# A change to a kernel

A Trainium2 kernel in raw Bass. Each change is traced through the code before it is run; then its result is given, and at the end why.

## The inputs

From the reference program:

~~~python
kernel_name = 'mk_gnn_ffn_d1_gnn_r32_d41fe6'
~~~

The reference program's inputs, by name, type and shape:

~~~text
x: float32 [96, 1024]
src: int32 [1536]
dst: int32 [1536]
edge_type_5: int32 [1536]
L0_gnn_edge_type_weights: float32 [4]
L0_gnn_wq: float32 [1024, 1024]
L0_gnn_bq: float32 [1024]
L0_gnn_wk: float32 [1024, 1024]
L0_gnn_bk: float32 [1024]
L0_gnn_wv: float32 [1024, 1024]
L0_gnn_bv: float32 [1024]
L0_gnn_wiq: float32 [1024, 1024]
L0_gnn_biq: float32 [1024]
L0_gnn_wik: float32 [1024, 1024]
L0_gnn_bik: float32 [1024]
L0_gnn_wiv: float32 [1024, 1024]
L0_gnn_biv: float32 [1024]
L0_gnn_wo: float32 [1024, 1024]
L0_gnn_bo: float32 [1024]
L0_ffn_W1: float32 [8, 1024, 128]
L0_ffn_b1: float32 [8, 128]
L0_ffn_W2: float32 [8, 128, 1024]
L0_ffn_b2: float32 [8, 1024]
L0_ffn_Wr: float32 [1024, 8]
L0_ffn_br: float32 [8]
~~~

## The kernel

This version passes the check below. Parts that the changes do not touch are left out, as marked.

~~~python
from contextlib import ExitStack
import concourse.bass as bass
from concourse import mybir
ALU = mybir.AluOpType
ACT = mybir.ActivationFunctionType
F32 = mybir.dt.float32
F32R = mybir.dt.float32r
BF16 = mybir.dt.bfloat16
I32 = mybir.dt.int32
AX_X = mybir.AxisListType.X
P = 128
N = 96
D = 1024
KT = D // P
HEADS = 16
HD = D // HEADS
EDGES = 1536
EC = EDGES // P
EXPERTS = 8
TYPES = 4
EPS = 1e-5
SCALE = 1.0 / HD ** 0.5
ABSENT = -1.0e30
WQ, WK, WIQ, WIK, WV, WIV, WO, W1, W2 = range(9)
MATS = 9
STATIONARY = (WQ, WIQ, WIK)
HALF_FIRST = (WK, WV, WIV, W1)
PER = 2
HALF = D // 2
KG = KT // 2
CPM = 4
CHUNKS = MATS * CPM
ORDER = [(WQ, i) for i in range(CPM)]
ORDER += [(WK, 0), (WK, 1), (WIQ, 0), (WK, 2), (WK, 3), (WIQ, 1), (WV, 0), (WIK, 0), (WV, 1), (WIK, 1), (WIQ, 2), (WV, 2), (WIQ, 3), (WIK, 2), (WV, 3), (WIK, 3)]
ORDER += [(m, i) for m in (WIV, WO, W1, W2) for i in range(CPM)]
WHOLE = [c for c in range(CHUNKS) if ORDER[c][0] in STATIONARY]
SPLIT = [c for c in range(CHUNKS) if ORDER[c][0] not in STATIONARY]
DIGIT = 16
RING = 8
PARTS = 5
WARM = 8
WARM_2 = 4
WARM_LN = 10
WARM_XN = 4
ACC = 3
def gnn_ffn_kernel(nc, xT, x, weights, cols, edge_cols, edge_rows, type_weights, bo, b1, br, b2, out):
    ctx = ExitStack()
    with ctx:
        def sb(name, shape, dt=F32):
            return ctx.enter_context(nc.sbuf_tensor(name, shape, dt))
        def bank(name):
            return ctx.enter_context(nc.psum_tensor(name, [P, 512], F32))
        def sem(name):
            return ctx.enter_context(nc.semaphore(name))
# ... lines 55 to 60 left out
        q2 = sb("q2", [P, KT, N])
        k2 = sb("k2", [P, KT, N])
# ... lines 63 to 66 left out
        a_hi = sb("a_hi", [P, KT, N], F32R)
        a_lo = sb("a_lo", [P, KT, N], F32R)
        g_hi = sb("g_hi", [P, KT, N], F32R)
        g_lo = sb("g_lo", [P, KT, N], F32R)
        v2n = sb("v2n", [N, HEADS, HD])
        nat = v2n[:, :, :].rearrange("p h d -> p (h d)")
# ... lines 73 to 88 left out
        rstd_n = sb("rstd_n", [N, 2])
        rdiag = sb("rdiag", [N, N])
        cols_sb = sb("cols_sb", [P, 6 + EXPERTS, 8])
        bias = cols_sb[:, 0:6, :]
# ... lines 93 to 98 left out
        mhalf = sb("mhalf", [N, 1])
        ecol = sb("ecol", [P, 3, EC], I32)
        ecol_f = sb("ecol_f", [P, 3, EC])
        erow = probT[0:2, :, :, :].rearrange("p g h n -> p (g h n)").bitcast(I32)
        erow_b = v2n[0:2, :, :].rearrange("p h d -> p (h d)").bitcast(BF16)[:, 0:EDGES]
        key_w = sb("key_w", [2, P], BF16)
        key_w_i = sb("key_w_i", [2, P], I32)
        keys = prob[:, :, :, :].rearrange("p g h n -> p (g h n)")
        key_col = sb("key_col", [P, EC])
        weight_of_col = sb("weight_of_col", [P, EC])
        later = x1_all[:, 0:P]
        same = k2[:, :, :].rearrange("p t n -> p (t n)").bitcast(BF16)
        dup = sb("dup", [P, 2, EC])
        code = sb("code", [P, EC])
        iota_i = x1_all[:, P:P + N].bitcast(I32)
        iota_f = x1_all[:, P + N:P + 2 * N]
        src_hot = k2[:, :, :].rearrange("p t n -> p (t n)").bitcast(BF16)[:, 0:EC * N].rearrange("p (c n) -> p c n", c=EC)
        dst_hot = hid_all[:, :].bitcast(BF16)[:, 0:EC * N].rearrange("p (c n) -> p c n", c=EC)
        cell = sb("cell", [N, N])
        digit_i = sb("digit_i", [N, N], I32)
        cell_t = sb("cell_t", [N, N])
        mask = sb("mask", [N, N])
        tw = sb("tw", [N, 4, TYPES])
        smax = sb("smax", [N, 4, 4])
        ssum = sb("ssum", [N, 4, 4])
        sinv = sb("sinv", [N, 4, 4])
# ... lines 125 to 130 left out
        warm = b1_all[:, 0:256].bitcast(BF16)
        acc = [bank(f"acc{i}") for i in range(ACC)]
        aux = [bank(f"aux{i}") for i in range(4)]
        stat = bank("stat")
# ... lines 135 to 144 left out
        chunk_done = sem("chunk_done")
        evac = sem("evac")
# ... lines 147 to 157 left out
        rstd_n_ready = sem("rstd_n_ready")
# ... lines 159 to 166 left out
        keys_out = sem("keys_out")
        codes_ready = sem("codes_ready")
        src_ready = sem("src_ready")
        dst_ready = sem("dst_ready")
# ... lines 171 to 175 left out
        exped = sem("exped")
        prob_normed = sem("prob_normed")
        probT_done = sem("probT_done")
        probT_out = sem("probT_out")
        xc_hi = sem("xc_hi")
        xc_lo = sem("xc_lo")
        k_nat = sem("k_nat")
        kT_done = sem("kT_done")
        k_ready = sem("k_ready")
        v_nat = sem("v_nat")
        vT_done = sem("vT_done")
        v_ready = sem("v_ready")
        v_hi = sem("v_hi")
        v_lo = sem("v_lo")
        v2n_out = sem("v2n_out")
        heads_done = sem("heads_done")
        ao_ready = sem("ao_ready")
        ao_hi = sem("ao_hi")
        ao_lo = sem("ao_lo")
# ... lines 195 to 215 left out
        block = ctx.enter_context(nc.Block())
        def pair_of(t, p):
            return t[:, PER * p:PER * (p + 1), :]
        def quad(t, i):
            return t[:, KG * i:KG * (i + 1), :]
        def pair_psum(b):
            return b[:, 0:PER * N].rearrange("p (t n) -> p t n", t=PER)
        def cut(t, i):
            return t[:, HALF * i:HALF * (i + 1)]
        def quad_psum(b):
            return b[:, 0:KG * N].rearrange("p (t n) -> p t n", t=KG)
        nat_bank = {(WK, 0): stat, (WK, 1): aux[3], (WV, 0): stat, (WV, 1): stat, (WIV, 0): acc[0],
                    (WIV, 1): acc[1], (WO, 0): acc[2], (WO, 1): stat, (W1, 0): acc[0], (W1, 1): acc[1],
                    (W2, 0): acc[2], (W2, 1): stat}
        W2_QUARTERS = ((stat, 0, HALF // 2), (acc[0], HALF // 2, HALF))
        def chunk_of(c):
            m, i = ORDER[c]
            return (m, i % 2, i // 2) if m in HALF_FIRST else (m, i // 2, i % 2)
        def parts_of(c):
            return SPLIT.index(c) % PARTS
        def acc_of(c):
            return acc[WHOLE.index(c) % ACC]
        def landed(engine, c):
            engine.wait_ge(w_landed[c % RING], 16 * (c // RING + 1))
        @block.sync
        def _(sp):
            sp.dma_start(x_sb[:, :, :], xT).then_inc(x_landed, 16)
            for c in range(CHUNKS):
                if c >= RING:
                    old = c - RING
                    if old in SPLIT:
                        sp.wait_ge(lo_done, SPLIT.index(old) + 1)
                    else:
                        sp.wait_ge(chunk_done, old + 1)
# ... lines 250 to 256 left out
        def _(pool):
# ... lines 258 to 277 left out
            pool.wait_ge(var_out, 1)
            pool.tensor_tensor(rstd_n[:, 0:1], rscr_n[:, 0:1], mhalf[:, :], ALU.pow).then_inc(rstd_n_ready, 1)
            pool.wait_ge(codes_ready, 1)
            for c in range(EC):
# ... lines 282 to 284 left out
            pool.wait_ge(xn_landed, 32)
            pool.tensor_tensor(x1[:, :], x1[:, :], hid[:, :], ALU.add).then_inc(xb_ready, 1)
            pool.wait_ge(var_out, 2)
            pool.tensor_tensor(rstd_n[:, 1:2], rscr_n[:, 1:2], mhalf[:, :], ALU.pow).then_inc(rstd_n_ready, 1)
        @block.scalar
        def _(act):
            act.dma_start(cols_sb[:, :, :], cols).then_inc(cols_landed, 16)
            act.dma_start(ecol[:, :, :], edge_cols).then_inc(edges_landed, 16)
            act.dma_start(erow[:, :], edge_rows).then_inc(rows_landed, 16)
            act.dma_start(tw[:, 0, :], type_weights.to_broadcast([N, TYPES])).then_inc(small_landed, 16)
            act.dma_start(br_sb[:, :], br.to_broadcast([N, EXPERTS])).then_inc(small_landed, 16)
            act.wait_ge(centered, 2)
            act.activation(sq[:, :, :], xc[:, :, :], ACT.Square).then_inc(squared, 1)
            act.copy(g_hi[:, :, :], xc[:, :, :]).then_inc(xc_hi, 1)
            for i in range(3):
                act.wait_ge(keys_done, i + 1)
                act.copy(keys[:, 512 * i:512 * (i + 1)], aux[i][:, :]).then_inc(keys_out, 1)
            def split_hi(c):
                landed(act, c)
                if SPLIT.index(c) >= PARTS:
                    act.wait_ge(chunk_done, SPLIT[SPLIT.index(c) - PARTS] + 1)
                act.copy(w_hi[:, parts_of(c)], ring[:, c % RING]).then_inc(hi_done, 1)
            def natural_out(m, h, done):
                act.wait_ge(chunk_done, ORDER.index((m, 2 * h + 1)) + 1)
                act.activation(cut(nat, h), nat_bank[m, h][0:N, :], ACT.Copy, scale=rstd_n[:, 0:1]).then_inc(done, 1)
            landed(act, 4)
            act.copy(w_hi[:, parts_of(4), 0:PER], ring[:, 4 % RING, 0:PER]).then_inc(early_hi, 1)
            act.copy(w_hi[:, parts_of(4), PER:], ring[:, 4 % RING, PER:]).then_inc(hi_done, 1)
            split_hi(5)
            split_hi(7)
            act.wait_ge(rstd_n_ready, 1)
            natural_out(WK, 0, k_nat)
            split_hi(8)
            act.wait_ge(small_landed, 32)
            act.activation(tw[:, 1, :], tw[:, 0, :], ACT.Abs).then_inc(act_step, 1)
            act.wait_ge(act_step, 1)
            act.activation(tw[:, 2, :], tw[:, 1, :], ACT.Exp, scale=-1.0).then_inc(act_step, 1)
            act.wait_ge(act_step, 2)
            act.activation(tw[:, 3, :], tw[:, 2, :], ACT.Ln, bias=1.0).then_inc(tw_ready, 1)
            split_hi(10)
            natural_out(WK, 1, k_nat)
            def softmax_exp(g):
                act.wait_ge(prob_ready, g + 1)
                for i in range(4):
                    last = act.activation(prob[0:N, g, i], prob[0:N, g, i], ACT.Exp, bias=smax[:, g, i:i + 1],
                                          accum_out=ssum[:, g, i:i + 1])
                last.then_inc(exped, 1)
            def gelu(i):
                act.wait_ge(hid_ready, i + 1)
                act.activation(cut(hid, i), cut(hid, i), ACT.Gelu).then_inc(gelu_done, 1)
                act.wait_ge(gelu_done, i + 1)
                act.wait_ge(gate_ready, 1)
                for e in range(4 * i, 4 * i + 4):
                    units = hid[:, P * e:P * (e + 1)]
                    last = act.activation(units, units, ACT.Copy, scale=gate[:, e:e + 1])
                last.then_inc(weighed, 1)
            def hidden_hi(i):
                act.wait_ge(hidT_done, i + 1)
                act.copy(quad(g_hi, i), quad_psum(aux[i])).then_inc(hid_hi, 1)
            def probT_copy(g):
                act.wait_ge(probT_done, g + 1)
                act.copy(probT[0:N, g], aux[g][0:N, 0:4 * N].rearrange("p (h n) -> p h n", h=4)).then_inc(probT_out, 1)
            def v2n_copy(i):
                act.wait_ge(chunk_done, 22 + 2 * i)
                act.copy(v2n[:, 8 * i:8 * i + 8], nat_bank[WIV, i][0:N, :].rearrange("p (h d) -> p h d", h=8))\
                    .then_inc(v2n_out, 1)
            def attention_hi(i):
                act.wait_ge(ao_ready, i + 1)
                act.copy(quad(a_hi, i), quad(ao, i)).then_inc(ao_hi, 1)
            def value_hi(i):
                act.wait_ge(v_ready, i + 1)
                act.copy(quad(a_hi, i), quad(v, i)).then_inc(v_hi, 1)
            split_hi(12)
            split_hi(15)
            act.wait_ge(kT_done, 2)
            natural_out(WV, 0, v_nat)
            value_hi(0)
            softmax_exp(0)
            softmax_exp(1)
            split_hi(18)
            split_hi(20)
            split_hi(21)
            natural_out(WV, 1, v_nat)
            split_hi(22)
            value_hi(1)
            split_hi(23)
            act.wait_ge(cells_done, 1)
            act.dma_start(x1[:, :], x).then_inc(xn_landed, 16)
            act.dma_start(hid[:, :], bo.to_broadcast([N, D])).then_inc(xn_landed, 16)
            act.dma_start(b1_sb[:, :], b1.to_broadcast([N, D])).then_inc(small_landed, 16)
            probT_copy(0)
            probT_copy(1)
            softmax_exp(2)
            v2n_copy(0)
            softmax_exp(3)
            split_hi(24)
            attention_hi(0)
            split_hi(25)
# ... lines 383 to 391 left out
            for i in range(4):
                act.wait_ge(xnT_done, i + 1)
                act.copy(pair_of(a_hi, i), pair_psum(aux[i])).then_inc(xn_hi, 1)
            for i in range(4):
                act.wait_ge(xn_lo, i + 1)
                act.copy(pair_of(xnT, i), pair_psum(aux[i])).then_inc(xnT_out, 1)
            for i in range(2):
                act.activation(x1_sq[i], cut(hid, i), ACT.Square, scale=1.0 / D ** 0.5, accum_out=x1_var[:, i:i + 1])\
# ... lines 400 to 402 left out
            act.wait_ge(logits_ready, 1)
            act.activation(gate[:, :], logit[:, :], ACT.Exp, bias=ntop[:, :]).then_inc(gate_exped, 1)
            act.activation(ntop[:, :], ntop[:, :], ACT.Gelu)
            split_hi(33)
            act.wait_ge(gateT_done, 1)
            act.copy(gateT[:, :], aux[3][0:EXPERTS, 0:N]).then_inc(gateT_out, 1)
            gelu(0)
            split_hi(34)
# ... lines 411 to 415 left out
        def _(dve):
            steps = [0]
            def then(ins):
                steps[0] += 1
                ins.then_inc(step, 1)
                dve.wait_ge(step, steps[0])
            def pair(c):
                return acc_of(c)[:, 0:PER * N].rearrange("p (t n) -> p t n", t=PER)
            def biases(m, p):
                return bias[:, m, PER * p:PER * (p + 1)].unsqueeze(2).to_broadcast([P, PER, N])
            rstd_pair = rstd[:, :].unsqueeze(1).to_broadcast([P, PER, N])
# ... lines 427 to 430 left out
            for i in range(2):
                dve.tensor_tensor(quad(xc, i), quad(x_sb, i), stat[:, 0:N].unsqueeze(1).to_broadcast([P, KG, N]),
                                  ALU.subtract).then_inc(centered, 1)
            dve.wait_ge(squared, 1)
            dve.tensor_reduce(part[:, 1], sq[:, :, :].rearrange("p t n -> p n t"), axis=AX_X, op=ALU.add)\
# ... lines 436 to 444 left out
            then(dve.scalar_tensor_tensor(key_col[:, :], ecol_f[:, 0, :], float(N), ecol_f[:, 1, :],
                                          ALU.mult, ALU.add))
            dve.wait_ge(var_done, 1)
            dve.tensor_scalar(rscr_n[:, 0:1], stat[0:N, 128:129], EPS, None, ALU.add).then_inc(var_out, 1)
            dve.wait_ge(rstd_n_ready, 1)
            dve.tensor_scalar(rdiag[:, :], ident[0:N, 0:N], rstd_n[:, 0:1], None, ALU.mult).then_inc(rdiag_ready, 1)
            dve.wait_ge(rstd_done, 1)
            then(dve.tensor_copy(rstd[:, :], stat[:, 256:256 + N]))
            dve.wait_ge(cols_landed, 16)
            def evacuate(c):
                m, p = ORDER[c]
                dve.wait_ge(chunk_done, c + 1)
                if m == WQ:
                    then(dve.tensor_tensor(pair_of(q, p), pair(c), rstd_pair, ALU.mult))
                    dve.tensor_tensor(pair_of(q, p), pair_of(q, p), biases(0, p), ALU.add).then_inc(evac, 1)
                else:
                    to = {WIQ: q2, WIK: k2}[m]
                    b = {WIQ: 2, WIK: 3}[m]
                    dve.tensor_tensor(pair_of(to, p), pair(c), biases(b, p), ALU.add).then_inc(evac, 1)
            def count_later():
                dve.wait_ge(keys_out, 3)
                for c in range(EC):
                    last = dve.scalar_tensor_tensor(same[:, P * c:P * (c + 1)], keys[:, P * c:P * (c + 1)],
                                                    key_col[:, c:c + 1], later[:, :], ALU.is_equal, ALU.mult,
                                                    accum_out=dup[:, 0, c:c + 1])
                then(last)
            def one_hot_sources():
                then(dve.scalar_tensor_tensor(dup[:, 1], dup[:, 0], float(P), ecol_f[:, 0, :], ALU.mult, ALU.add))
                dve.tensor_tensor(src_hot[:, :, :], iota_f[:, :].unsqueeze(1).to_broadcast([P, EC, N]),
                                  dup[:, 1, :].unsqueeze(2).to_broadcast([P, EC, N]), ALU.is_equal)\
                    .then_inc(src_ready, 1)
            def build_mask():
                dve.wait_ge(tw_ready, 1)
                then(dve.scalar_tensor_tensor(tw[:, 1, :], tw[:, 0, :], 0.0, tw[:, 3, :], ALU.max, ALU.add))
                dve.wait_ge(cells_done, 1)
                then(dve.scalar_tensor_tensor(cell[:, :], ident[0:N, 0:N], 2.0 * TYPES / DIGIT, aux[3][0:N, 0:N],
                                              ALU.mult, ALU.add))
                then(dve.tensor_scalar(mask[:, :], cell[:, :], 0.0, ABSENT, ALU.is_equal, ALU.mult))
                then(dve.tensor_scalar(digit_i[:, :], cell[:, :].bitcast(I32), 22, 7,
                                       ALU.logical_shift_right, ALU.bitwise_and))
                then(dve.tensor_copy(cell[:, :], digit_i[:, :]))
                for t in range(TYPES):
                    then(dve.tensor_scalar(cell_t[:, :], cell[:, :], float((0, 2, 3, 4)[t]), tw[:, 1, t:t + 1],
                                           ALU.is_equal, ALU.mult))
                    then(dve.tensor_tensor(mask[:, :], mask[:, :], cell_t[:, :], ALU.add))
            def scores(g):
                dve.wait_ge(scores_done, g // 2 + 1)
                s = prob[0:N, g]
                dve.scalar_tensor_tensor(s, aux[g][0:N, 0:4 * N].rearrange("p (h n) -> p h n", h=4), SCALE,
                                         mask[:, :].unsqueeze(1).to_broadcast([N, 4, N]), ALU.mult, ALU.add)\
                    .then_inc(scores_out, 1)
                dve.wait_ge(scores_out, g + 1)
                then(dve.tensor_reduce(smax[:, g], s, axis=AX_X, op=ALU.max))
                dve.tensor_scalar(smax[:, g], smax[:, g], -1.0, None, ALU.mult).then_inc(prob_ready, 1)
            def normalise(g):
                dve.wait_ge(exped, g + 1)
                s = prob[0:N, g]
                then(dve.reciprocal(sinv[:, g], ssum[:, g]))
                dve.tensor_tensor(s, s, sinv[:, g].unsqueeze(2).to_broadcast([N, 4, N]), ALU.mult)\
                    .then_inc(prob_normed, 1)
            def split_lo(c):
                dve.wait_ge(hi_done, SPLIT.index(c) + 1)
                dve.tensor_tensor(w_lo[:, parts_of(c)], ring[:, c % RING], w_hi[:, parts_of(c)].bitcast(F32),
                                  ALU.subtract).then_inc(lo_done, 1)
            def key_tiles(i):
                dve.wait_ge(kT_done, i + 1)
                dve.tensor_tensor(quad(k, i), quad_psum(aux[i]),
                                  bias[:, 1, KG * i:KG * (i + 1)].unsqueeze(2).to_broadcast([P, KG, N]), ALU.add)\
                    .then_inc(k_ready, 1)
            def value_tiles(i):
                dve.wait_ge(vT_done, i + 1)
                dve.tensor_tensor(quad(v, i), quad_psum((aux[0], stat)[i]),
                                  bias[:, 4, KG * i:KG * (i + 1)].unsqueeze(2).to_broadcast([P, KG, N]), ALU.add)\
                    .then_inc(v_ready, 1)
            def value_lo(i):
                dve.wait_ge(v_ready, i + 1)
                dve.wait_ge(v_hi, i + 1)
                dve.tensor_tensor(quad(a_lo, i), quad(v, i), quad(a_hi, i).bitcast(F32), ALU.subtract).then_inc(v_lo, 1)
            evacuate(0)
            dve.wait_ge(xc_hi, 1)
            dve.tensor_tensor(g_lo[:, :, :], xc[:, :, :], g_hi[:, :, :].bitcast(F32), ALU.subtract).then_inc(xc_lo, 1)
            evacuate(1)
            evacuate(2)
            dve.wait_ge(early_hi, 1)
            dve.tensor_tensor(w_lo[:, parts_of(4), 0:PER], ring[:, 4 % RING, 0:PER],
                              w_hi[:, parts_of(4), 0:PER].bitcast(F32), ALU.subtract).then_inc(early_lo, 1)
            dve.wait_ge(hi_done, 1)
            dve.tensor_tensor(w_lo[:, parts_of(4), PER:], ring[:, 4 % RING, PER:],
                              w_hi[:, parts_of(4), PER:].bitcast(F32), ALU.subtract).then_inc(lo_done, 1)
            evacuate(3)
            split_lo(5)
            split_lo(7)
            split_lo(8)
            evacuate(6)
            count_later()
            key_tiles(0)
            split_lo(10)
            key_tiles(1)
            evacuate(9)
            one_hot_sources()
            split_lo(12)
            build_mask()
            evacuate(11)
            split_lo(15)
            evacuate(13)
            value_tiles(0)
            value_lo(0)
            evacuate(14)
            def attention_sum(i):
                dve.wait_ge(heads_done, i + 1)
                dve.tensor_tensor(quad(ao, i), quad_psum(aux[i]),
                                  bias[:, 5, KG * i:KG * (i + 1)].unsqueeze(2).to_broadcast([P, KG, N]), ALU.add)\
                    .then_inc(ao_ready, 1)
            def attention_lo(i):
                dve.wait_ge(ao_ready, i + 1)
                dve.wait_ge(ao_hi, i + 1)
                dve.tensor_tensor(quad(a_lo, i), quad(ao, i), quad(a_hi, i).bitcast(F32), ALU.subtract)\
                    .then_inc(ao_lo, 1)
            def first_residual(i):
                dve.wait_ge(chunk_done, 27 + i)
                dve.scalar_tensor_tensor(cut(x1, i), nat_bank[WO, i][0:N, :], 1.0, cut(x1, i), ALU.mult, ALU.add,
                                         accum_out=x1_sum[:, i:i + 1]).then_inc(x1_ready, 1)
            scores(0)
            scores(1)
            normalise(0)
            normalise(1)
            split_lo(18)
            evacuate(16)
            split_lo(20)
            evacuate(17)
            split_lo(21)
            split_lo(22)
            evacuate(19)
            value_tiles(1)
            value_lo(1)
            scores(2)
            scores(3)
            normalise(2)
            split_lo(23)
            normalise(3)
            attention_sum(0)
            split_lo(24)
            attention_lo(0)
            split_lo(25)
            split_lo(26)
            attention_sum(1)
            attention_lo(1)
# ... lines 592 to 598 left out
            for i in range(4):
                dve.tensor_scalar(hid[:, PER * P * i:PER * P * (i + 1)], x1[:, PER * P * i:PER * P * (i + 1)],
                                  x1_mean[:, :], None, ALU.subtract).then_inc(x1_centered, 1)
            for i in range(4):
                dve.wait_ge(xn_hi, i + 1)
# ... lines 604 to 606 left out
            dve.wait_ge(x1_squared, 2)
            dve.tensor_scalar(rscr_n[:, 1:2], x1_var[:, 0:1], x1_var[:, 1:2], EPS, ALU.add, ALU.add).then_inc(var_out, 1)
            split_lo(30)
            dve.wait_ge(logits_done, 1)
            dve.wait_ge(small_landed, 48)
            dve.wait_ge(rstd_n_ready, 2)
            then(dve.scalar_tensor_tensor(logit[:, :], aux[2][0:N, 0:EXPERTS], rstd_n[:, 1:2], br_sb[:, :],
                                          ALU.mult, ALU.add))
# ... lines 615 to 621 left out
            def hidden(i):
                dve.wait_ge(chunk_done, 30 + 2 * i)
                dve.scalar_tensor_tensor(cut(hid, i), nat_bank[W1, i][0:N, :], rstd_n[:, 1:2], cut(b1_sb, i),
                                         ALU.mult, ALU.add).then_inc(hid_ready, 1)
            def hidden_lo(i):
                dve.wait_ge(hid_hi, i + 1)
                dve.tensor_tensor(quad(g_lo, i), quad_psum(aux[i]), quad(g_hi, i).bitcast(F32), ALU.subtract)\
                    .then_inc(hid_lo, 1)
# ... lines 630 to 645 left out
        def _(pe):
            def stationary_chunk(c, rhs, ready):
                landed(pe, c)
                if WHOLE.index(c) >= ACC:
                    pe.wait_ge(evac, WHOLE.index(c) - ACC + 1)
                w = ring[:, c % RING].rearrange("p a b -> p (a b)").rearrange("p (t k j) -> p t k j", t=PER, k=KT)
                for t in range(PER):
                    for kt in range(KT):
                        if t == 0:
                            ready(kt)
                        last = nc.tensor.matmul(acc_of(c)[:, N * t:N * (t + 1)], w[:, t, kt],
                                                rhs[:, kt], start=(kt == 0), stop=(kt == KT - 1))
                last.then_inc(chunk_done, 1)
            def nothing(kt):
                pass
            def split_chunk(c, hi, lo, bank=None, first=0, end=HALF, made=None, first_made=None):
                m, kg, h = chunk_of(c)
                if first_made is not None:
                    pe.wait_ge(first_made, 1)
                else:
                    pe.wait_ge(lo_done, SPLIT.index(c) + 1)
                out_ = (bank or nat_bank[m, h])[0:N, first:end]
                for i in range(KG):
                    kt = KG * kg + i
                    if first_made is not None and i == PER:
                        pe.wait_ge(lo_done, SPLIT.index(c) + 1)
                    if made is not None and kt % PER == 0:
                        pe.wait_ge(made, kt // PER + 1)
                    nc.tensor.matmul(out_, hi[:, kt], w_hi[:, parts_of(c), i, first:end], start=(m != W2 and kg == 0 and i == 0),
                                     stop=False)
                    nc.tensor.matmul(out_, hi[:, kt], w_lo[:, parts_of(c), i, first:end], start=False, stop=False)
                    last = nc.tensor.matmul(out_, lo[:, kt], w_hi[:, parts_of(c), i, first:end], start=False,
                                            stop=(kg == 1 and i == KG - 1))
                last.then_inc(chunk_done, 1)
            def keep_warm(n):
                idle = mean_w[:, :].bitcast(BF16)
                for i in range(n):
                    nc.tensor.matmul(acc[1][:, 0:2 * P], idle[:, 0:P], idle[:, :], start=True, stop=True)
# ... lines 684 to 687 left out
            pe.wait_ge(part_ready, 1)
            nc.tensor.matmul(stat[:, 0:N], mean_w[:, :], part[:, 0], start=True, stop=True).then_inc(mean_done, 1)
            for i in range(WARM_2):
                nc.tensor.matmul(acc[ACC - 1][:, :], warm[:, 0:P], warm[:, :], start=True, stop=True)
            def ready_centered(kt):
                if kt % 4 == 0:
                    pe.wait_ge(centered, kt // 4 + 1)
            stationary_chunk(0, xc, ready_centered)
            pe.wait_ge(sq_ready, 1)
            nc.tensor.matmul(stat[0:N, 128:129], part[:, 1], mean_w[:, 0:1], start=True, stop=True).then_inc(var_done, 1)
            stationary_chunk(1, xc, nothing)
            pe.wait_ge(rdiag_ready, 1)
            nc.tensor.matmul(stat[:, 256:256 + N], ones[:, :], rdiag[:, :], start=True, stop=True).then_inc(rstd_done, 1)
            pe.wait_ge(rows_ready, 1)
            for i in range(3):
                nc.tensor.matmul(aux[i][:, :], key_w[:, :], erow_b[:, 512 * i:512 * (i + 1)],
                                 start=True, stop=True).then_inc(keys_done, 1)
            def natural_transposed(to, rows, i, tiles=KG):
                for t in range(tiles):
                    kt = tiles * i + t
                    last = nc.tensor.transpose(to[:, N * t:N * (t + 1)], rows[:, P * kt:P * (kt + 1)], ident[0:N, 0:N])
                return last
            stationary_chunk(2, xc, nothing)
            stationary_chunk(3, xc, nothing)
            pe.wait_ge(xc_lo, 1)
            split_chunk(4, g_hi, g_lo, first_made=early_lo)
            split_chunk(5, g_hi, g_lo)
            def ready_q(kt):
                if kt == 0:
                    pe.wait_ge(evac, 4)
            def ready_k(kt):
                if kt % KG == 0:
                    pe.wait_ge(k_ready, kt // KG + 1)
            stationary_chunk(6, q, ready_q)
            split_chunk(7, g_hi, g_lo)
            pe.wait_ge(k_nat, 1)
            pe.wait_ge(keys_out, 3)
            natural_transposed(aux[0], nat, 0).then_inc(kT_done, 1)
            split_chunk(8, g_hi, g_lo)
            stationary_chunk(9, q, nothing)
            pe.wait_ge(k_nat, 2)
            natural_transposed(aux[1], nat, 1).then_inc(kT_done, 1)
            split_chunk(10, g_hi, g_lo)
            stationary_chunk(11, k, ready_k)
            pe.wait_ge(src_ready, 1)
            pe.wait_ge(dst_ready, 1)
            for c in range(EC):
                last = nc.tensor.matmul(aux[3][0:N, 0:N], src_hot[:, c], dst_hot[:, c],
                                        start=(c == 0), stop=(c == EC - 1))
            last.then_inc(cells_done, 1)
            split_chunk(12, g_hi, g_lo)
            stationary_chunk(13, k, nothing)
            pe.wait_ge(v_nat, 1)
            natural_transposed(aux[0], nat, 0).then_inc(vT_done, 1)
            stationary_chunk(14, q, nothing)
            def all_scores(half):
                for h in range(8 * half, 8 * half + 8):
                    g, i, s = 2 * (h // 8) + h % 2, (h % 8) // 2, HD * (h % 2)
                    last = nc.tensor.matmul(aux[g][0:N, N * i:N * (i + 1)], q2[s:s + HD, h // 2], k2[s:s + HD, h // 2],
                                            start=True, stop=True)
                last.then_inc(scores_done, 1)
            pe.wait_ge(evac, WHOLE.index(13) + 1)
            pe.wait_ge(v_ready, 1)
            all_scores(0)
            split_chunk(15, g_hi, g_lo)
            stationary_chunk(16, q, nothing)
            stationary_chunk(17, k, nothing)
            split_chunk(18, g_hi, g_lo)
            stationary_chunk(19, k, nothing)
            pe.wait_ge(v_nat, 2)
            natural_transposed(stat, nat, 1).then_inc(vT_done, 1)
            pe.wait_ge(v_lo, 1)
            split_chunk(20, a_hi, a_lo)
            pe.wait_ge(evac, len(WHOLE))
            all_scores(1)
            def probs_transposed(g):
                pe.wait_ge(prob_normed, g + 1)
                for i in range(4):
                    last = nc.tensor.transpose(aux[g][0:N, N * i:N * (i + 1)], prob[0:N, g, i], ident[0:N, 0:N])
                last.then_inc(probT_done, 1)
            def attend(i):
                pe.wait_ge(v2n_out, i + 1)
                pe.wait_ge(probT_out, 2 * i + 2)
                for t in range(4):
                    for s in range(2):
                        h = 2 * (4 * i + t) + s
                        g, j = 2 * (h // 8) + h % 2, (h % 8) // 2
                        last = nc.tensor.matmul(aux[i][HD * s:HD * (s + 1), N * t:N * (t + 1)], v2n[:, h],
                                                probT[0:N, g, j], start=True, stop=True)
                last.then_inc(heads_done, 1)
# ... lines 778 to 794 left out
            def b2_quarter(i):
                to, first, end = W2_QUARTERS[i]
                nc.tensor.matmul(to[0:N, first:end], gateT[:, :], b2_sb[:, HALF + first:HALF + end], start=True, stop=False)
            for i in range(4):
                pe.wait_ge(x1_centered, i + 1)
                natural_transposed(aux[i], hid, i, PER).then_inc(xnT_done, 1)
            keep_warm(WARM_XN)
            split_chunk(28, a_hi, a_lo, made=xn_lo)
# ... lines 803 to 809 left out
            pe.wait_ge(gate_ready, 1)
            nc.tensor.transpose(aux[3][0:EXPERTS, 0:N], gate[:, :], ident[0:N, 0:N]).then_inc(gateT_done, 1)
            pe.wait_ge(hid_ready, 1)
            pe.wait_ge(gateT_out, 1)
# ... lines 814 to 816 left out
            pe.wait_ge(weighed, 1)
            natural_transposed(aux[0], hid, 0).then_inc(hidT_done, 1)
            b2_quarter(1)
            nc.tensor.matmul(nat_bank[W2, 0][0:N, :], gateT[:, :], cut(b2_sb, 0), start=True, stop=False)
# ... lines 821 to 823 left out
            pe.wait_ge(weighed, 2)
            natural_transposed(aux[1], hid, 1).then_inc(hidT_done, 1)
            split_chunk(33, g_hi, g_lo, *W2_QUARTERS[1])
            pe.wait_ge(hid_lo, 2)
            split_chunk(34, g_hi, g_lo)
            for quarter in W2_QUARTERS:
                split_chunk(35, g_hi, g_lo, *quarter)
def kernel(x, src, dst, edge_type_5, L0_gnn_edge_type_weights, L0_gnn_wq, L0_gnn_bq, L0_gnn_wk, L0_gnn_bk, L0_gnn_wv,
           L0_gnn_bv, L0_gnn_wiq, L0_gnn_biq, L0_gnn_wik, L0_gnn_bik, L0_gnn_wiv, L0_gnn_biv, L0_gnn_wo, L0_gnn_bo,
           L0_ffn_W1, L0_ffn_b1, L0_ffn_W2, L0_ffn_b2, L0_ffn_Wr, L0_ffn_br):
    import numpy as np
    import concourse.bacc as bacc
    from concourse.bass_utils import run_bass_kernel_spmd
    a = np.asarray
    def stationary(w_out_in):
        return a(w_out_in).reshape(CPM, PER, P, KT, P).transpose(0, 4, 1, 3, 2).reshape(CPM, P, KG, HALF)
    def moving(w_in_out, half_first=False):
        order = (3, 0, 2, 1, 4) if half_first else (0, 3, 2, 1, 4)
        return w_in_out.reshape(2, KG, P, 2, HALF).transpose(order).reshape(CPM, P, KG, HALF)
    mats = [stationary(L0_gnn_wq), moving(a(L0_gnn_wk).T, half_first=True), stationary(L0_gnn_wiq),
            stationary(L0_gnn_wik), moving(a(L0_gnn_wv).T, half_first=True),
            moving(a(L0_gnn_wiv).T, half_first=True), moving(a(L0_gnn_wo).T), moving(a(L0_ffn_W1).transpose(1, 0, 2), half_first=True), moving(a(L0_ffn_W2))]
    biases = np.stack([a(b).reshape(8, P) for b in (L0_gnn_bq, L0_gnn_bk, L0_gnn_biq, L0_gnn_bik, L0_gnn_bv,
                                                    L0_gnn_biv)])
    router = a(L0_ffn_Wr).reshape(KT, P, EXPERTS)
    edges = np.stack([a(e) for e in (src, dst, edge_type_5)])
    arrays = {
        "xT": np.ascontiguousarray(a(x).T.reshape(KT, P, N).transpose(1, 0, 2)),
        "x": a(x),
        "weights": np.stack([mats[m][i] for m, i in ORDER]),
        "cols": np.ascontiguousarray(np.concatenate([biases.transpose(2, 0, 1), router.transpose(1, 0, 2)], axis=1)),
        "edge_cols": np.ascontiguousarray(edges.reshape(3, EC, P).transpose(2, 0, 1)),
        "edge_rows": np.ascontiguousarray(edges[0:2]),
        "type_weights": a(L0_gnn_edge_type_weights).reshape(1, TYPES),
# ... lines 858 to 863 left out
    args = [nc.dram_tensor(n, v.shape, mybir.dt.from_np(v.dtype), kind="ExternalInput").ap() for n, v in arrays.items()]
    args.append(nc.dram_tensor("out", (N, D), F32, kind="ExternalOutput").ap())
# ... lines 866 to 869 left out
~~~

## The check

Each version is built for the chip and then run in the instruction-level simulator with its race detector on. The run must end, and the outputs must be finite and agree with the reference within bounds. A version can fail by a data race, a semaphore race, a deadlock, NaN or inf, wrong values, a read of memory that it has not written, or a refusal by the build. The simulator fills memory that was never written with NaN and refuses most reads of bytes that still belong to an earlier tile. The race detector takes semaphore waits and drains, with what follows from them, as order. Queue order serves between TensorE's matmuls and transposes, except in the row-tile case below; on another engine it does not order a compute instruction's write after an earlier compute instruction's read, whatever the distance. It also counts as data races, when nothing orders them, two engines on one PSUM bank and 32-partition quadrant, reads included; two matmuls from different row tiles of one tiling mode into one bank and quadrant; and two Pool instructions in which different Q7 cores both read or both write the same 16 partitions, the cores being counted from each operand's start partition. A wait on an engine's compute instruction covers its earlier compute instructions. Most reads of SBUF or PSUM bytes last written under another tensor's name are refused, padding included.

## Change 1, to the kernel above

~~~diff
--- before.py
+++ after.py
@@ -23,15 +23,15 @@
 ABSENT = -1.0e30
 WQ, WK, WIQ, WIK, WV, WIV, WO, W1, W2 = range(9)
 MATS = 9
-STATIONARY = (WQ, WIQ, WIK)
-HALF_FIRST = (WK, WV, WIV, W1)
+STATIONARY = (WQ, WIK)
+HALF_FIRST = (WK, WIQ, WV, WIV, W1)
 PER = 2
 HALF = D // 2
 KG = KT // 2
 CPM = 4
 CHUNKS = MATS * CPM
-ORDER = [(WQ, i) for i in range(CPM)]
-ORDER += [(WK, 0), (WK, 1), (WIQ, 0), (WK, 2), (WK, 3), (WIQ, 1), (WV, 0), (WIK, 0), (WV, 1), (WIK, 1), (WIQ, 2), (WV, 2), (WIQ, 3), (WIK, 2), (WV, 3), (WIK, 3)]
+ORDER = [(m, i) for m in (WQ, WK, WIQ) for i in range(CPM)]
+ORDER += [(WIK, 0), (WV, 0), (WIK, 1), (WV, 1), (WIK, 2), (WV, 2), (WV, 3), (WIK, 3)]
 ORDER += [(m, i) for m in (WIV, WO, W1, W2) for i in range(CPM)]
 WHOLE = [c for c in range(CHUNKS) if ORDER[c][0] in STATIONARY]
 SPLIT = [c for c in range(CHUNKS) if ORDER[c][0] not in STATIONARY]
@@ -112,7 +112,7 @@
         code = sb("code", [P, EC])
         iota_i = x1_all[:, P:P + N].bitcast(I32)
         iota_f = x1_all[:, P + N:P + 2 * N]
-        src_hot = k2[:, :, :].rearrange("p t n -> p (t n)").bitcast(BF16)[:, 0:EC * N].rearrange("p (c n) -> p c n", c=EC)
+        src_hot = q2[:, :, :].rearrange("p t n -> p (t n)").bitcast(BF16)[:, 0:EC * N].rearrange("p (c n) -> p c n", c=EC)
         dst_hot = hid_all[:, :].bitcast(BF16)[:, 0:EC * N].rearrange("p (c n) -> p c n", c=EC)
         cell = sb("cell", [N, N])
         digit_i = sb("digit_i", [N, N], I32)
@@ -182,6 +182,11 @@
         k_nat = sem("k_nat")
         kT_done = sem("kT_done")
         k_ready = sem("k_ready")
+        q_hi = sem("q_hi")
+        q_lo = sem("q_lo")
+        q2_nat = sem("q2_nat")
+        q2T_done = sem("q2T_done")
+        q2_ready = sem("q2_ready")
         v_nat = sem("v_nat")
         vT_done = sem("vT_done")
         v_ready = sem("v_ready")
@@ -224,7 +229,7 @@
             return t[:, HALF * i:HALF * (i + 1)]
         def quad_psum(b):
             return b[:, 0:KG * N].rearrange("p (t n) -> p t n", t=KG)
-        nat_bank = {(WK, 0): stat, (WK, 1): aux[3], (WV, 0): stat, (WV, 1): stat, (WIV, 0): acc[0],
+        nat_bank = {(WK, 0): stat, (WK, 1): aux[3], (WIQ, 0): acc[1], (WIQ, 1): acc[2], (WV, 0): stat, (WV, 1): stat, (WIV, 0): acc[0],
                     (WIV, 1): acc[1], (WO, 0): acc[2], (WO, 1): stat, (W1, 0): acc[0], (W1, 1): acc[1],
                     (W2, 0): acc[2], (W2, 1): stat}
         W2_QUARTERS = ((stat, 0, HALF // 2), (acc[0], HALF // 2, HALF))
@@ -306,23 +311,34 @@
                 act.copy(w_hi[:, parts_of(c)], ring[:, c % RING]).then_inc(hi_done, 1)
             def natural_out(m, h, done):
                 act.wait_ge(chunk_done, ORDER.index((m, 2 * h + 1)) + 1)
-                act.activation(cut(nat, h), nat_bank[m, h][0:N, :], ACT.Copy, scale=rstd_n[:, 0:1]).then_inc(done, 1)
+                scale = 1.0 if m == WIQ else rstd_n[:, 0:1]
+                act.activation(cut(nat, h), nat_bank[m, h][0:N, :], ACT.Copy, scale=scale).then_inc(done, 1)
             landed(act, 4)
             act.copy(w_hi[:, parts_of(4), 0:PER], ring[:, 4 % RING, 0:PER]).then_inc(early_hi, 1)
             act.copy(w_hi[:, parts_of(4), PER:], ring[:, 4 % RING, PER:]).then_inc(hi_done, 1)
             split_hi(5)
+            act.wait_ge(evac, 4)
+            act.copy(a_hi[:, :, :], q[:, :, :]).then_inc(q_hi, 1)
+            split_hi(6)
+            act.wait_ge(rstd_n_ready, 1)
             split_hi(7)
-            act.wait_ge(rstd_n_ready, 1)
             natural_out(WK, 0, k_nat)
             split_hi(8)
+            natural_out(WK, 1, k_nat)
+            split_hi(9)
+            split_hi(10)
+            act.wait_ge(kT_done, 1)
+            natural_out(WIQ, 0, q2_nat)
+            split_hi(11)
             act.wait_ge(small_landed, 32)
             act.activation(tw[:, 1, :], tw[:, 0, :], ACT.Abs).then_inc(act_step, 1)
             act.wait_ge(act_step, 1)
             act.activation(tw[:, 2, :], tw[:, 1, :], ACT.Exp, scale=-1.0).then_inc(act_step, 1)
             act.wait_ge(act_step, 2)
             act.activation(tw[:, 3, :], tw[:, 2, :], ACT.Ln, bias=1.0).then_inc(tw_ready, 1)
-            split_hi(10)
-            natural_out(WK, 1, k_nat)
+            split_hi(13)
+            act.wait_ge(kT_done, 2)
+            natural_out(WIQ, 1, q2_nat)
             def softmax_exp(g):
                 act.wait_ge(prob_ready, g + 1)
                 for i in range(4):
@@ -354,14 +370,14 @@
             def value_hi(i):
                 act.wait_ge(v_ready, i + 1)
                 act.copy(quad(a_hi, i), quad(v, i)).then_inc(v_hi, 1)
-            split_hi(12)
             split_hi(15)
-            act.wait_ge(kT_done, 2)
+            split_hi(17)
+            act.wait_ge(q2T_done, 2)
             natural_out(WV, 0, v_nat)
-            value_hi(0)
+            split_hi(18)
             softmax_exp(0)
             softmax_exp(1)
-            split_hi(18)
+            value_hi(0)
             split_hi(20)
             split_hi(21)
             natural_out(WV, 1, v_nat)
@@ -458,12 +474,9 @@
                     then(dve.tensor_tensor(pair_of(q, p), pair(c), rstd_pair, ALU.mult))
                     dve.tensor_tensor(pair_of(q, p), pair_of(q, p), biases(0, p), ALU.add).then_inc(evac, 1)
                 else:
-                    to = {WIQ: q2, WIK: k2}[m]
-                    b = {WIQ: 2, WIK: 3}[m]
-                    dve.tensor_tensor(pair_of(to, p), pair(c), biases(b, p), ALU.add).then_inc(evac, 1)
-            def count_later():
-                dve.wait_ge(keys_out, 3)
-                for c in range(EC):
+                    dve.tensor_tensor(pair_of(k2, p), pair(c), biases(3, p), ALU.add).then_inc(evac, 1)
+            def count_later(columns):
+                for c in columns:
                     last = dve.scalar_tensor_tensor(same[:, P * c:P * (c + 1)], keys[:, P * c:P * (c + 1)],
                                                     key_col[:, c:c + 1], later[:, :], ALU.is_equal, ALU.mult,
                                                     accum_out=dup[:, 0, c:c + 1])
@@ -511,9 +524,14 @@
                 dve.tensor_tensor(quad(k, i), quad_psum(aux[i]),
                                   bias[:, 1, KG * i:KG * (i + 1)].unsqueeze(2).to_broadcast([P, KG, N]), ALU.add)\
                     .then_inc(k_ready, 1)
+            def query_tiles(i):
+                dve.wait_ge(q2T_done, i + 1)
+                dve.tensor_tensor(quad(q2, i), quad_psum(aux[i]),
+                                  bias[:, 2, KG * i:KG * (i + 1)].unsqueeze(2).to_broadcast([P, KG, N]), ALU.add)\
+                    .then_inc(q2_ready, 1)
             def value_tiles(i):
                 dve.wait_ge(vT_done, i + 1)
-                dve.tensor_tensor(quad(v, i), quad_psum((aux[0], stat)[i]),
+                dve.tensor_tensor(quad(v, i), quad_psum((aux[2], stat)[i]),
                                   bias[:, 4, KG * i:KG * (i + 1)].unsqueeze(2).to_broadcast([P, KG, N]), ALU.add)\
                     .then_inc(v_ready, 1)
             def value_lo(i):
@@ -533,22 +551,23 @@
                               w_hi[:, parts_of(4), PER:].bitcast(F32), ALU.subtract).then_inc(lo_done, 1)
             evacuate(3)
             split_lo(5)
-            split_lo(7)
-            split_lo(8)
-            evacuate(6)
-            count_later()
+            dve.wait_ge(q_hi, 1)
+            dve.tensor_tensor(a_lo[:, :, :], q[:, :, :], a_hi[:, :, :].bitcast(F32), ALU.subtract).then_inc(q_lo, 1)
+            dve.wait_ge(keys_out, 3)
+            for i, c in enumerate(range(6, 10)):
+                split_lo(c)
+                count_later(range(EC // 4 * i, EC // 4 * (i + 1)))
+            split_lo(10)
             key_tiles(0)
-            split_lo(10)
             key_tiles(1)
-            evacuate(9)
+            split_lo(11)
             one_hot_sources()
-            split_lo(12)
+            split_lo(13)
+            evacuate(12)
             build_mask()
-            evacuate(11)
             split_lo(15)
-            evacuate(13)
-            value_tiles(0)
-            value_lo(0)
+            query_tiles(0)
+            query_tiles(1)
             evacuate(14)
             def attention_sum(i):
                 dve.wait_ge(heads_done, i + 1)
@@ -564,14 +583,16 @@
                 dve.wait_ge(chunk_done, 27 + i)
                 dve.scalar_tensor_tensor(cut(x1, i), nat_bank[WO, i][0:N, :], 1.0, cut(x1, i), ALU.mult, ALU.add,
                                          accum_out=x1_sum[:, i:i + 1]).then_inc(x1_ready, 1)
+            split_lo(17)
             scores(0)
+            split_lo(18)
             scores(1)
+            evacuate(16)
+            value_tiles(0)
             normalise(0)
+            value_lo(0)
             normalise(1)
-            split_lo(18)
-            evacuate(16)
             split_lo(20)
-            evacuate(17)
             split_lo(21)
             split_lo(22)
             evacuate(19)
@@ -712,46 +733,49 @@
             pe.wait_ge(xc_lo, 1)
             split_chunk(4, g_hi, g_lo, first_made=early_lo)
             split_chunk(5, g_hi, g_lo)
-            def ready_q(kt):
-                if kt == 0:
-                    pe.wait_ge(evac, 4)
+            split_chunk(6, g_hi, g_lo)
+            pe.wait_ge(k_nat, 1)
+            pe.wait_ge(keys_out, 3)
+            natural_transposed(aux[0], nat, 0).then_inc(kT_done, 1)
+            split_chunk(7, g_hi, g_lo)
+            pe.wait_ge(q_lo, 1)
+            split_chunk(8, a_hi, a_lo)
+            pe.wait_ge(k_nat, 2)
+            natural_transposed(aux[1], nat, 1).then_inc(kT_done, 1)
+            split_chunk(9, a_hi, a_lo)
+            split_chunk(10, a_hi, a_lo)
+            pe.wait_ge(q2_nat, 1)
+            pe.wait_ge(k_ready, 1)
+            natural_transposed(aux[0], nat, 0).then_inc(q2T_done, 1)
+            split_chunk(11, a_hi, a_lo)
             def ready_k(kt):
                 if kt % KG == 0:
                     pe.wait_ge(k_ready, kt // KG + 1)
-            stationary_chunk(6, q, ready_q)
-            split_chunk(7, g_hi, g_lo)
-            pe.wait_ge(k_nat, 1)
-            pe.wait_ge(keys_out, 3)
-            natural_transposed(aux[0], nat, 0).then_inc(kT_done, 1)
-            split_chunk(8, g_hi, g_lo)
-            stationary_chunk(9, q, nothing)
-            pe.wait_ge(k_nat, 2)
-            natural_transposed(aux[1], nat, 1).then_inc(kT_done, 1)
-            split_chunk(10, g_hi, g_lo)
-            stationary_chunk(11, k, ready_k)
+            stationary_chunk(12, k, ready_k)
+            pe.wait_ge(q2_nat, 2)
+            natural_transposed(aux[1], nat, 1).then_inc(q2T_done, 1)
             pe.wait_ge(src_ready, 1)
             pe.wait_ge(dst_ready, 1)
             for c in range(EC):
                 last = nc.tensor.matmul(aux[3][0:N, 0:N], src_hot[:, c], dst_hot[:, c],
                                         start=(c == 0), stop=(c == EC - 1))
             last.then_inc(cells_done, 1)
-            split_chunk(12, g_hi, g_lo)
-            stationary_chunk(13, k, nothing)
-            pe.wait_ge(v_nat, 1)
-            natural_transposed(aux[0], nat, 0).then_inc(vT_done, 1)
-            stationary_chunk(14, q, nothing)
+            split_chunk(13, g_hi, g_lo)
+            stationary_chunk(14, k, nothing)
+            split_chunk(15, g_hi, g_lo)
             def all_scores(half):
                 for h in range(8 * half, 8 * half + 8):
                     g, i, s = 2 * (h // 8) + h % 2, (h % 8) // 2, HD * (h % 2)
                     last = nc.tensor.matmul(aux[g][0:N, N * i:N * (i + 1)], q2[s:s + HD, h // 2], k2[s:s + HD, h // 2],
                                             start=True, stop=True)
                 last.then_inc(scores_done, 1)
-            pe.wait_ge(evac, WHOLE.index(13) + 1)
-            pe.wait_ge(v_ready, 1)
+            pe.wait_ge(evac, WHOLE.index(14) + 1)
+            pe.wait_ge(q2_ready, 2)
             all_scores(0)
-            split_chunk(15, g_hi, g_lo)
-            stationary_chunk(16, q, nothing)
-            stationary_chunk(17, k, nothing)
+            stationary_chunk(16, k, nothing)
+            pe.wait_ge(v_nat, 1)
+            natural_transposed(aux[2], nat, 0).then_inc(vT_done, 1)
+            split_chunk(17, g_hi, g_lo)
             split_chunk(18, g_hi, g_lo)
             stationary_chunk(19, k, nothing)
             pe.wait_ge(v_nat, 2)
@@ -840,7 +864,7 @@
     def moving(w_in_out, half_first=False):
         order = (3, 0, 2, 1, 4) if half_first else (0, 3, 2, 1, 4)
         return w_in_out.reshape(2, KG, P, 2, HALF).transpose(order).reshape(CPM, P, KG, HALF)
-    mats = [stationary(L0_gnn_wq), moving(a(L0_gnn_wk).T, half_first=True), stationary(L0_gnn_wiq),
+    mats = [stationary(L0_gnn_wq), moving(a(L0_gnn_wk).T, half_first=True), moving(a(L0_gnn_wiq).T, half_first=True),
             stationary(L0_gnn_wik), moving(a(L0_gnn_wv).T, half_first=True),
             moving(a(L0_gnn_wiv).T, half_first=True), moving(a(L0_gnn_wo).T), moving(a(L0_ffn_W1).transpose(1, 0, 2), half_first=True), moving(a(L0_ffn_W2))]
     biases = np.stack([a(b).reshape(8, P) for b in (L0_gnn_bq, L0_gnn_bk, L0_gnn_biq, L0_gnn_bik, L0_gnn_bv,
~~~

### Trace

1. Hunks in order.
 - Constants: WIQ moves from STATIONARY to HALF_FIRST. ORDER becomes WQ c0-3, WK c4-7, WIQ c8-11, WIK0 c12, WV0 c13, WIK1 c14, WV1 c15, WIK2 c16, WV2 c17, WV3 c18, WIK3 c19, and the rest is unchanged from c20.
 - `src_hot` becomes a view of q2 instead of k2.
 - Five semaphores are added: q_hi, q_lo, q2_nat, q2T_done, q2_ready.
 - `nat_bank` gains (WIQ,0)=acc[1] and (WIQ,1)=acc[2].
 - Scalar queue: `natural_out` takes scale 1.0 for WIQ, q is copied into a_hi, and the splits are reordered.
 - Vector queue: `evacuate` keeps only WQ and WIK, `count_later` is cut in four, `query_tiles` is added, `value_tiles(0)` reads aux[2], and the order changes.
 - Tensor queue: c8-11 use a_hi/a_lo, q2 transposes go through aux[0]/aux[1], and V's first half goes through aux[2].
 - Host: wiq is packed by `moving(...T, half_first=True)`.

2. Derived tables. WHOLE = 0,1,2,3,12,14,16,19, so acc_of gives 0,1,2,0,1,2,0,1. SPLIT = 4..11,13,15,17,18,20..35, with indices 0..7,8,9,10,11,12... PE issues chunks 0..19 in numeric order, so chunk_done = c+1 holds. Scalar splits run 4..11,13,15,17,18,20,21,22,23 and Vector splits run in the same order, so hi_done and lo_done counts match SPLIT.index+1.

3. Math of q2. c8-11 compute q @ wiq.T, with q already normalised and biased; hence scale 1.0 rather than rstd, and `bias[:, 2, ...]` is added in `query_tiles`. For WIQ, `chunk_of` returns (m, i%2, i//2): c8,c9 are half 0 with kg 0,1, and c10,c11 half 1. The packing is the one WK uses. The values agree.

4. Does a_hi/a_lo hold q when c8 reads it? Scalar: `act.wait_ge(evac, 4)` covers evacuate(0..3), then the copy increments q_hi. Vector waits q_hi, writes a_lo and increments q_lo. PE waits `q_lo, 1` before c8. The next writer of a_hi is value_hi(0), behind v_ready 1, which follows vT_done 1, which PE posts after c11. a_lo is rewritten by value_lo(0), behind the same vT_done. Both are ordered.

5. acc[1] and acc[2]. c8 starts acc[1], last used by chunk 1; q_lo implies evac 4. c10 starts acc[2], whose chunk 2 is evacuated by the same wait. c12 writes acc[1] while its own wait is only evac>=2; is natural_out(WIQ,0)'s read protected? PE passes `q2_nat, 1` before c11, ahead of c12. c14 rewrites acc[2] with evac>=3, but `q2_nat, 2` is passed after c12. c16 on acc[0] needs evac>=4 and c19 on acc[1] needs evac>=5, which is evacuate(12). c20 on acc[0] needs chunk 16's evacuation: `v_lo, 1` comes from value_lo(0), placed after evacuate(16). c22 on acc[1] follows evac>=8.

6. stat and aux. WK0 in stat is read before k_nat 1; c13 comes much later. c17 reuses stat after `v_nat, 1`. vT for half 1 overwrites stat after `v_nat, 2`. aux[0]: keys (keys_out 3), kT, then q2T after `k_ready, 1`; then scores after `q2_ready, 2`. aux[1]: q2T half 1 follows c12, whose ready_k waits k_ready 2 at kt=4. aux[2]: the old keys were copied, V half 0 lands there, and all_scores(1) writes g=2 only after evac 8; evacuate(19) follows value_tiles(0) on Vector, so that wait covers the read. aux[3]: WK1 is read before k_nat 2; cells follow; build_mask's read precedes evac 8. No simultaneous bank access emerges.

7. nat (v2n). WIQ0 overwrites columns 0-511 after `kT_done, 1`; WIQ1 the other half after `kT_done, 2`; WV0 and WV1 after `q2T_done, 2`. erow_b sits under v2n too, but natural_out(WK,0) waits chunk_done 6, and PE issued the key matmuls before chunk 2. Closed by that wait.

8. src_hot in q2. one_hot_sources writes it; PE's cell matmuls read it; query_tiles(0) overwrites q2. q2T_done 1 is posted before the cells matmuls, so that wait alone would not protect them. Vector, however, runs build_mask first, which has `dve.wait_ge(cells_done, 1)`. Safe. evacuate(12) now precedes build_mask and writes k2, which holds only `same`; every count_later call ends in `then(last)`, so that write-after-write is waited. The four ranges are 0-2, 3-5, 6-8, 9-11, all 12 columns. keys under prob is overwritten by scores(0), again after those step waits.

9. all_scores(0) reads q2 and k2 tiles 0-3: `evac >= WHOLE.index(14)+1` = 6 covers chunks 12 and 14, and q2_ready 2 covers q2. For tiles 4-7, evac 8 covers chunks 16 and 19.

10. Split buffers. split_hi(9), index 5, waits chunk_done 5 (chunk 4); 13 waits 8 (chunk 7); 17 waits 10 (chunk 9); 21 waits 14 (chunk 13); 24 waits 19 (chunk 18). w_lo follows through hi_done. Ring: c12 waits lo_done 1, c16 waits lo_done 5 (old 8), c20 waits chunk_done 13 (old 12), c22 waits chunk_done 15 (old 14). All correct.

11. Deadlock walk. Scalar: 4, 5, q_hi (needs evacuate(3); Vector needs hi_done 2 only after that), 6, 7, WK0 (chunk_done 6), 8, WK1 (chunk_done 8; PE chunk 7 needs lo 7, available), 9, 10, WIQ0 (chunk_done 10; needs lo 9 and k_nat 2, both given), 11, 13, WIQ1 (chunk_done 12). Vector: lo 10, key_tiles(0), key_tiles(1), lo 11, one-hot, lo 13, evacuate(12), build_mask. PE's q2T0 needs k_ready 1, before lo 11; fine. Cells need src_ready, already given.

12. Later part: Scalar 15, 17, WV0 (chunk_done 16). PE c15 needs lo 15; scores need evac 6 (evacuate(14), before lo 17). lo 18 needs WV0, met after c15. scores(1), evacuate(16), then vT after `v_nat, 1`. softmax 0 and 1 need prob_ready 1,2, then value_hi(0), which value_lo(0) needs after normalise(0). c17 and c18 have lo. WV1 (chunk_done 19) precedes split 22, which lo 22 needs; c19 needs only evac 5. No cycle.

13. Legality. The new Scalar copy writes F32R in SBUF as the other a_hi copies do; the transposes write fp32 to PSUM. Five more semaphores is small; the visible ones are far below the 256 the Trainium skill gives per core. SBUF is not enlarged.

14. Left out partly: kernel. Aliases of q, k, v, and the waits for v_lo 2 are unseen; the moves shown shorten q's use and delay v's first write. No visible fault arose. The riskiest new access is query_tiles(0) overwriting src_hot in q2, closed by build_mask's `dve.wait_ge(cells_done, 1)`. The forecast is that the version will pass.

Verdict before the run: it passes the check (chance of passing: 87 in 100).

### Result

The version passed the check.

## Why change 1 passed

A near version failed with a data race:

~~~text
RaceCondition: Single-core race (core 0)
WRITE(k2) without proper synchronization with prior op READ(k2) which is PE instruction #211, but this WRITE is only synchronized with PE instructions through #206.
Prior Instruction I-914 :  PE Matmult wait:S[dst_ready]>=1 out=[dt.float32@aux3_set:[[512, 96], [1, 96]]] in=[dt.bfloat16@hid_all_set:[[2048, 128], [1, 96]], dt.bfloat16@k2_set:[[1536, 128], [1, 96]]] start_tensor_calc=True stop_tensor_calc=False tile_size=(128, 128) tile_position=(0, 0) 
[cut]
~~~

From that version to this one:

~~~diff
--- before.py
+++ after.py
@@ -113,5 +113,5 @@
         iota_i = x1_all[:, P:P + N].bitcast(I32)
         iota_f = x1_all[:, P + N:P + 2 * N]
-        src_hot = k2[:, :, :].rearrange("p t n -> p (t n)").bitcast(BF16)[:, 0:EC * N].rearrange("p (c n) -> p c n", c=EC)
+        src_hot = q2[:, :, :].rearrange("p t n -> p (t n)").bitcast(BF16)[:, 0:EC * N].rearrange("p (c n) -> p c n", c=EC)
         dst_hot = hid_all[:, :].bitcast(BF16)[:, 0:EC * N].rearrange("p (c n) -> p c n", c=EC)
         cell = sb("cell", [N, N])
~~~

The riskiest spot is the life of `src_hot`. PE reads it in the matmuls that post `cells_done`, while the new order puts `evacuate(12)`, a write of `k2`, before `build_mask()` on the Vector queue. `evacuate(12)` waits only for `chunk_done` 13, which PE posts before those matmuls. The line that keeps this right is `src_hot = q2[:, :, :]...`. In `q2` the next writer is `query_tiles(0)`, and it follows `build_mask()` with its `dve.wait_ge(cells_done, 1)`. The wait in `query_tiles(0)`, `q2T_done` 1, would not suffice: PE posts it before chunk 11.

The near version left `src_hot` in `k2`. Its message names a WRITE(k2) ordered after PE only through #206, against a read at #211 of `k2_set` into `aux3_set` with `start_tensor_calc=True`. The writer is not printed, but is likely `evacuate(12)`: the count fits chunk 12 ending at #206, four transposes, then the first cell matmul at #211.

In the earlier kernel `src_hot` was also in `k2`, but `evacuate(11)`, the first WIK evacuation in Vector order to follow, stood after `build_mask()`. The deciding rule, from the check and the code, is that a write on one engine needs a wait covering the other engine's earlier read.

On a chip. No chip run of this version is shown, and a pass in the simulator leaves that open.

The trace in hindsight. The forecast was right. Step 8 decided it: it saw that `q2T_done` 1 precedes the cell matmuls, that `build_mask` supplies the `cells_done` wait before `query_tiles(0)`, and that `evacuate(12)` now writes `k2` ahead of `build_mask`, with only `same` left there. Recounted, the chunk, bank, evacuation, split-buffer and ring numbers in steps 2, 5, 9 and 10 hold.

Step 14 leaves the aliases of `q`, `k`, `v` and the unseen waits open; the pass shows that the checker found no fault there.

To carry over. When an evacuation moves ahead of the block that waits for a matmul, check every buffer it writes for views that the matmul still reads, and compare the semaphore value it waits for with the place of those reads in the PE order.
